# A change to a kernel

A Trainium2 kernel in raw Bass. Each change is traced through the code before it is run; then its result is given, and at the end why.

## The inputs

From the reference program:

~~~python
kernel_name = 'mk_vit_tower_d1_tok_img768_r4_5db87c'
~~~

The reference program's inputs, by name, type and shape:

~~~text
x: float32 [4, 3, 112, 112]
L0_tok_w: float32 [192, 3, 8, 8]
L0_tok_b: float32 [192]
L0_attn_qkv_w: float32 [576, 192]
L0_attn_qkv_b: float32 [576]
L0_attn_out_w: float32 [192, 192]
L0_attn_out_b: float32 [192]
L0_ffn_Wr: float32 [16, 192]
L0_ffn_W1: float32 [16, 192, 768]
L0_ffn_b1: float32 [16, 768]
L0_ffn_W2: float32 [16, 768, 192]
L0_ffn_b2: float32 [16, 192]
~~~

## The kernel

This version passes the check below. Parts that the changes do not touch are left out, as marked.

~~~python
from contextlib import ExitStack
import concourse.bass as bass
from concourse import mybir
F32 = mybir.dt.float32
BF16 = mybir.dt.bfloat16
U32 = mybir.dt.uint32
I32 = mybir.dt.int32
ALU = mybir.AluOpType
ACT = mybir.ActivationFunctionType
AX = mybir.AxisListType.X
P = 128
IMG = 4
TP = 98
NQ = 2 * TP
NT = 2 * IMG
TOK = NT * TP
D = 192
KC = 96
H, HD = 12, 16
PARTS = 3
STACK = (((0, 1, 2), (3, 4), (5,)), ((0, 3, 5), (1, 4), (2,)))
TILES = 3
XW, YW = 2 * NQ, NQ
LOW = 32
NE, FF = 16, 768
FC = FF // P
CAP = P
NOV = 12
ROW = D + 2
RING = 8
EOG = 4
LAST = NE - 1
W2R = FC * D + FC
HALF = P // 2
PAIRS = FC // 2
W1R = PAIRS * 3 * P
XS_LOADS = ((0, 4), (4, 10), (10, 16))
GATHERED, EARLY = 3, 2
GATHER_BANKS = (4, 6, 7)
COUNTS_BANK = 5
AWAKE = {("A1", 0): 2, ("A3", 1): 4, ("S2", 1): 6,
         ("N", 0): 3, ("N", 1): 3, ("N", 2): 3, ("N", 3): 3,
         ("D1", 3): 3, ("D2", 3): 1, ("D3", 3): 6, ("E1", 3): 1}
AWAKE_TOKENS = 6
AWAKE_GATHER = 2
AWAKE_VALUES = 3
WARM_SCALES = 2
GROUP = 4
PROBS = 2 * GROUP
MAGIC = 12582912.0
BIG = 65536.0
LARGE = 1e30
EPS = 1e-5
BANKS = (5, 6, 7)
FILL_HEAD, FILL_TAIL = 4, 0
C_ID, C_MAGIC, C_EXPERT, C_E128, C_THR, C_TRI16, C_OVC, C_I12, C_LT = 0, 128, 140, 156, 172, 178, 434, 450, 462
C_PICK = C_LT + TP
C_N = C_PICK + H
def schedule():
    order = [(kind, 0, 0) for kind in ("A1", "A2", "A3", "S1", "S2")]
    order += [(kind, 1, 0) for kind in ("A1", "A2", "A3", "S1", "S2")]
    beside = {0: ("A1", 2), 2: ("A2", 2), 4: ("A3", 2), 6: ("S1", 2), 8: ("S2", 2)}
    for s in range(H):
        order.append(("B", 0, s))
# ... lines 65 to 78 left out
        done = 0
# ... lines 80 to 89 left out
def vit_block(nc, xp, wtok, tokb, wqkv, wout, wr, w1, w2, b2, consts, out):
    order = schedule()
    piece, free_from, users = {}, {bank: 0 for bank in BANKS}, {bank: 0 for bank in BANKS}
    for at, (kind, b, _) in enumerate(order):
        if kind in ("B", "C", "L", "G", "Q", "V", "S1", "S2", "R"):
            continue
        for i in range(2 if kind in ("A2", "D1") else 1):
            bank = min(BANKS, key=lambda x: free_from[x])
            if (kind, b) == ("E3", IMG - 1):
# ... lines 99 to 101 left out
            users[bank] += 1
            free_from[bank] = (order.index(("S2", b, 0)) if kind == "A2" else at) + 1
    with ExitStack() as ctx:
        def sb(name, shape, dt=F32):
            return ctx.enter_context(nc.sbuf_tensor(name, shape, dt))
        def sem(name):
            return ctx.enter_context(nc.semaphore(name))
        ps = ctx.enter_context(nc.psum_tensor("ps", [P, 8, 512], F32))
        halves_out = nc.dram_tensor("halves_out", (2 * TOK + (EOG + 1) * CAP, D), F32, kind="Internal").ap()
        slots = nc.dram_tensor("slots", ((NE + NOV) * CAP, ROW), F32, kind="Internal").ap()
        parts_out = nc.dram_tensor("parts_out", (IMG, PARTS, 2 * D, NQ), BF16, kind="Internal").ap()
        con = sb("con", [P, C_N])
        x_sb = sb("x_sb", [TP, 2 * TOK])
        warm = sb("warm", [P, 2])
        xq = sb("xq", [KC, 2, TOK], BF16)
        wt_sb = sb("wt_sb", [KC, 2 * D])
        wtq = sb("wtq", [KC, 2, D], BF16)
        amax = sb("amax", [KC, 2])
        qs = sb("qs", [2, 4])
        sc = sb("sc", [P, 5])
        ones = sb("ones", [P, P])
        onesb = sb("onesb", [TP, TP], BF16)
        ltb = sb("ltb", [TP, TP], BF16)
        wqkv_sb = sb("wqkv_sb", [P, 2, 3 * D])
        wo_sb = sb("wo_sb", [P, 2, D])
        wr_sb = sb("wr_sb", [P, 2, NE])
        minus = sb("minus", [P, P], BF16)
        rowb = sb("rowb", [TP, D])
        h = sb("h", [TP, NT, D])
        stats = sb("stats", [TP, NT, 6])
        mv = sb("mv", [TP, NT, 2])
        rstd = sb("rstd", [TP, NT])
        var = sb("var", [TP, NT])
        power = sb("power", [TP, NT])
        xn1 = sb("xn1", [TP, NT, D])
        xnT = sb("xnT", [P, 2, NQ])
        token_room = sb("token_room", [P, TOK])
        pick_room = sb("pick_room", [P, TOK + 2])
        parts = sb("parts", [P, PARTS, TILES * NQ], BF16)
        room = sb("room", [P, 3 * H * NQ])
        qst, kst = (room[:, 3 * H * NQ // 2 * i:3 * H * NQ // 2 * (i + 1)].bitcast(BF16)
                    .rearrange("p (b h n) -> p b h n", b=3, h=H) for i in range(2))
        vaug = sb("vaug", [TP, 3, 2, H, 32])
# ... lines 145 to 179 left out
        def view(width):
            taken[0] += width
            return room[:, taken[0] - width:taken[0]]
        xs = view(NE * ROW).rearrange("p (e c) -> p e c", e=NE)
        xsT = view(9 * CAP).rearrange("p (b k n) -> p b k n", b=3, k=3)
# ... lines 185 to 189 left out
        token_no = token_room[:, :]
        slot_int, slot_no = token_room[0:TP, 0:CAP].bitcast(I32), token_room[0:TP, CAP:2 * CAP]
        at_slot = prob_more[:, 0:(IMG - EARLY) * 2 * GATHERED * CAP].rearrange("p (t n) -> p t n",
                                                                               t=(IMG - EARLY) * 2)
        one_hot, last_id = pick_room[:, 0:TOK], pick_room[:, TOK:TOK + 2]
        split_in = [x_sb[:, 0:NT * D].rearrange("p (t d) -> p t d", t=NT), h]
        extra_cmp = view(NE * NE)[0:TP, :]
        extra_e = view(3 * NE)[0:TP, :].rearrange("p (i e) -> p i e", i=3)
        extra_val = view(2 * NT * NE)[0:TP, :].rearrange("p (i t e) -> p i t e", i=2, t=NT)
        extra_sel = view(2 * NT * NE)[0:TP, :].rearrange("p (k t e) -> p k t e", k=2, t=NT)
        extra_slotf = view(2 * NT)[0:TP, :].rearrange("p (k t) -> p k t", k=2)
        extra_slot = view(2 * NT)[0:TP, :].bitcast(U32).rearrange("p (k t) -> p k t", k=2)
        extra_idf = view(NOV + 1)[0:1, :]
        extra_id = view(NOV + 1)[0:1, :].bitcast(I32)
        ident = con[:, C_ID:C_ID + P]
        con_in, x_in, wt_in, small_in, row_in, pad_in = (sem(n) for n in
            ("con_in", "x_in", "wt_in", "small_in", "row_in", "pad_in"))
        ring_in = [sem(f"ring_in{i}") for i in range(RING)]
        scales_ready, clipped, weights_quantised = sem("scales_ready"), sem("clipped"), sem("weights_quantised")
        dve_link, pool_link = sem("dve_link"), sem("pool_link")
        pool_set = sem("pool_set")
        padded = sem("padded")
        amax_ready, amax_turned, scale_diag, scale_spread, quantised = (sem(n) for n in
            ("amax_ready", "amax_turned", "scale_diag", "scale_spread", "quantised"))
        tok_done, h_ready, xn1_ready = sem("tok_done"), sem("h_ready"), sem("xn1_ready")
        misc_ready = sem("misc_ready")
        bank_read = {bank: sem(f"bank_read{bank}") for bank in BANKS}
        var_ready, rstd_ready = sem("var_ready"), sem("rstd_ready")
        part_ready, rest_ready, stack_in = sem("part_ready"), sem("rest_ready"), sem("stack_in")
        part_stored = [sem(f"part_stored{p}") for p in range(PARTS)]
        vaug_ready, minus_ready, ltb_ready, copied = (sem(n) for n in ("vaug_ready", "minus_ready", "ltb_ready", "copied"))
        mxp_ready, pick_ready, rows_zeroed = sem("mxp_ready"), sem("pick_ready"), sem("rows_zeroed")
        s_done, mx_ready = sem("s_done"), sem("mx_ready")
        st_done, exp_done, pv_done, oT_ready = (sem(n) for n in ("st_done", "exp_done", "pv_done", "oT_ready"))
        xn2_ready, lexp_ready, mask_ready, slot_ready, base_ready, rows_ready = (sem(n) for n in
            ("xn2_ready", "lexp_ready", "mask_ready", "slot_ready", "base_ready", "rows_ready"))
        halves_zeroed, scattered = sem("halves_zeroed"), sem("scattered")
        xs_in = [sem(f"xs_in{i}") for i in range(len(XS_LOADS))]
        t_done, xsT_ready, w1_done, gelu_done, w2_done, eo_ready, eog_ready = (sem(n) for n in
            ("t_done", "xsT_ready", "w1_done", "gelu_done", "w2_done", "eo_ready", "eog_ready"))
        added = [sem(f"added{i}") for i in range(EOG)]
        numbered, ids_known, chosen = sem("numbered"), sem("ids_known"), sem("chosen")
        halves_in = [sem(f"halves_in{c}") for c in range(IMG // 2)]
        last_sum, picked, summed, both_ready, out_ready, out_done = (sem(n) for n in
            ("last_sum", "picked", "summed", "both_ready", "out_ready", "out_done"))
        acc_ready, counted, counts_read, extra_known, extra_scattered = (sem(n) for n in
            ("acc_ready", "counted", "counts_read", "extra_known", "extra_scattered"))
        numbers_set, numbers_ready, outside_ready, within_ready, at_slot_ready, early_in = (sem(n) for n in
# ... lines 238 to 243 left out
        def load_of(e):
            return next(i for i, (first, end) in enumerate(XS_LOADS) if first <= e < end)
        block = ctx.enter_context(nc.Block())
        def bank_of(kind, b, i=0):
            return piece[kind, b, i][0]
        def bank_is_free(pe, kind, b, i=0):
            bank, turn, _ = piece[kind, b, i]
            if turn:
                pe.wait_ge(bank_read[bank], turn)
        def prob(n):
            return probs[n // GROUP % 2][:, n % GROUP]
        def computed(eng, kind, b, i=0):
            eng.wait_ge(misc_ready, piece[kind, b, i][2] + 1)
        def read_out(eng, kind, b, i=0):
            bank, turn, _ = piece[kind, b, i]
            eng.wait_ge(bank_read[bank], turn + 1)
        def freed_by(kind, b, i=0):
            return bank_read[piece[kind, b, i][0]]
        def hidden_block(e, m):
            return ps[:, 2 * (e % 2) + m % 2, CAP * (m // 2):CAP * (m // 2 + 1)]
        def extra_hidden_block(m):
            return ps[:, 6 + m % 2, CAP * (m // 2):CAP * (m // 2 + 1)]
        summed_halves = ps[:, 4, 0:D], ps[:, 5, 0:D]
        extra_summed_halves = ps[:, 0, 0:D], ps[:, 1, 0:D]
        def turned_in(bank):
            return ps[:, bank:bank + 2, 0:CAP].rearrange("p h (k n) -> p k h n", k=2)
        def extra_tiles(eng):
            eng.wait_ge(extra_known, 1)
            return eng.value_load(extra_id[0:1, NOV:NOV + 1], min_val=0, max_val=NOV)
        def later_tiles(eng, n, tile):
            with eng.If(n > 1):
                with eng.Fori(1, NOV) as i:
                    with eng.If(i < n):
                        tile(i)
        def bring_half(eng, k):
            for i in range(EOG):
                eng.wait_ge(added[i], 16 * len(range(i, LAST, EOG)))
            eng.wait_ge(extras_out, 1)
            eng.wait_ge(base_ready, IMG)
            for c in range(0, IMG, 2):
                at = TOK * k + NQ * c
                eng.dma_start(split_in[k][:, 2 * c:2 * c + 4, :],
                              halves_out[at:at + 2 * NQ, :].rearrange("(t p) d -> p t d", p=TP)
                              ).then_inc(halves_in[c // 2], 16)
        def store_out(eng, c):
            eng.wait_ge(out_ready, c + 1)
            eng.dma_start(out[NQ * c:NQ * (c + 1), :].rearrange("(t p) d -> p t d", p=TP),
                          base[:, 2 * c:2 * c + 2, :]).then_inc(out_done, 16)
        @block.sync
        def _(sp):
            sp.dma_start(x_sb[0:KC, :], xp).then_inc(x_in, 16)
            sp.dma_start(wt_sb[:, :], wtok).then_inc(wt_in, 16)
            sp.dma_start(wqkv_sb[:, :, :], wqkv).then_inc(small_in, 16)
            sp.dma_start(wo_sb[:, :, :], wout).then_inc(small_in, 16)
            sp.dma_start(wr_sb[:, :, :], wr).then_inc(small_in, 16)
            def load_first(e):
                r = e % RING
                sp.dma_start(ring1[:, r, :], w1[e]).then_inc(ring_in[r], 16)
            def load_second(e):
                r = e % RING
                sp.dma_start(ring2[:, r, :], w2[e]).then_inc(ring_in[r], 16)
                sp.dma_start(ringb[:, r, :], b2[e:e + 1, :].to_broadcast([P, D])).then_inc(ring_in[r], 16)
            def store_parts(b):
                for p in range(PARTS):
                    sp.wait_ge(part_ready, 2 * PARTS * b + 2 * p + 2)
                    sp.dma_start(parts_out[b, p].rearrange("(t p) n -> p t n", p=P),
                                 parts[:, p, :].rearrange("p (t n) -> p t n", t=TILES)).then_inc(part_stored[p], 16)
            def load_stacks(b):
                for p in range(PARTS):
                    sp.wait_ge(part_stored[p], 16 * (b + 1))
                    for i, stack in ((0, qst), (1, kst)):
                        for row in STACK[i][p]:
                            sp.dma_start(stack[HD * row:HD * (row + 1), b % 3, :, :],
                                         parts_out[b, p, D * i:D * (i + 1), :].rearrange("(f h) n -> f h n", h=H)
                                         ).then_inc(stack_in, 16)
            for kind, b, s in order:
                if kind == "S2":
                    store_parts(b)
                if kind == "S2" and b < 3:
                    load_stacks(b)
                if kind == "R":
                    sp.wait_ge(st_done, H * (b - 2))
                    load_stacks(b)
                if kind == "C" and s % 3 == 1:
                    sp.wait_ge(st_done, H * b + s)
                    if s % 2:
                        load_first(2 * b + s // 6)
                    else:
                        load_second(2 * b + s // 6)
                if kind == "E1" and b == 0:
                    sp.dma_start(halves_out[0:2 * TOK, :].rearrange("(t p) d -> p t d", p=TP),
                                 padrow[0:TP, 0, 0:D].unsqueeze(1).to_broadcast([TP, 2 * NT, D])
                                 ).then_inc(halves_zeroed, 16)
# ... lines 337 to 348 left out
            def load_extra(i):
                e = sp.value_load(extra_id[0:1, bass.ds(i, 1)], min_val=0, max_val=NE - 1)
                sp.dma_start(ring1[:, 0, :], w1[bass.ds(e, 1), :, :].rearrange("e p f -> (e p) f")
                             ).then_inc(extra_in, 16)
                sp.dma_start(ring2[:, 0, :], w2[bass.ds(e, 1), :, :].rearrange("e p f -> (e p) f")
                             ).then_inc(extra_in, 16)
                sp.dma_start(ringb[:, 0, :], b2[bass.ds(e, 1), :].to_broadcast([P, D])).then_inc(extra_in, 16)
                sp.dma_start(xs[:, 0, :], slots[bass.ds(i * CAP + NE * CAP, CAP), :]).then_inc(extra_in, 16)
# ... lines 357 to 362 left out
            def extra_tile(i):
                sp.wait_ge(extra_added, 16 * i)
                load_extra(i)
# ... lines 366 to 370 left out
        def image(ap, b):
            return ap.rearrange("p (k n) -> p k n", k=2)[:, :, NQ * b:NQ * (b + 1)]
        @block.gpsimd
        def _(pool):
            nc.gpsimd.iota(tokid[:, :, :], pattern=[[TOK, 2], [TP, NT]], base=0,
                           channel_multiplier=1).then_inc(pool_link, 1)
            nc.gpsimd.memset(padrow[:, :, 0:ROW - 1], 0.0).then_inc(pool_link, 1)
            nc.gpsimd.iota(padrow[:, :, ROW - 1:ROW].bitcast(U32), pattern=[[CAP, EOG + 1], [0, 1]], base=2 * TOK,
                           channel_multiplier=1).then_inc(pool_set, 1)
            pool.wait_ge(pool_link, 1)
            for k in range(2):
                nc.gpsimd.tensor_copy(rows[k][:, :, ROW - 1:ROW].bitcast(U32),
                                      tokid[:, k, :].unsqueeze(2)).then_inc(pool_set, 1)
            nc.gpsimd.memset(vaug[:, :, :, :, HD:32], 1.0).then_inc(pool_set, 1)
            nc.gpsimd.memset(power[:, :], -0.5).then_inc(pool_set, 1)
            nc.gpsimd.iota(slot_int, pattern=[[1, CAP]], base=0, channel_multiplier=0).then_inc(numbers_set, 1)
            pool.wait_ge(pool_set, 5)
            nc.gpsimd.memset(mxp[:, :, :], 0.0).then_inc(padded, 1)
            pool.wait_ge(padded, 1)
            for pad in (xnT, oTT, xn2T):
                nc.gpsimd.memset(pad[KC:P, :, :], 1.0).then_inc(padded, 1)
            pool.wait_ge(padded, 4)
            nc.gpsimd.memset(room[KC:P, :], 0.0).then_inc(rows_zeroed, 1)
            pool.wait_ge(rows_zeroed, 1)
            def root(tiles, count):
                pool.wait_ge(var_ready, count)
                some = slice(tiles[0], tiles[-1] + 1)
                nc.gpsimd.tensor_tensor(rstd[:, some], var[:, some], power[:, some], ALU.pow).then_inc(rstd_ready, 1)
            pool_links = [2]
            def link(ins):
                pool_links[0] += 1
                ins.then_inc(pool_link, 1)
                pool.wait_ge(pool_link, pool_links[0])
            def scatter(b):
                if b == 0:
                    pool.wait_ge(pad_in, 16 * (EOG + 1))
                    pool.wait_ge(pool_set, 3)
                if b == EARLY:
                    pool.wait_ge(early_in, 16)
                pool.wait_ge(rows_ready, b + 1)
                pool.wait_ge(gates_ready, b + 1)
                pool.wait_ge(slot_ready, b + 1)
                for i in range(2):
                    for k in range(2):
                        nc.gpsimd.indirect_dma_start(
                            slots, bass.IndirectOffsetOnAxis(slotu[:, b, k, i:i + 1], axis=0),
                            rows[k][:, 2 * b + i, :], None,
# ... lines 418 to 420 left out
            for kind, b, _ in order:
# ... lines 422 to 425 left out
                if kind == "E3":
                    pool.wait_ge(mask_ready, b + 1)
                    link(nc.gpsimd.tensor_tensor(acc[:, b + 1, :], acc[:, b, :], maskb[:, 0, :], ALU.add))
                    nc.gpsimd.tensor_tensor(acc[:, b + 1, :], acc[:, b + 1, :], maskb[:, 1, :],
                                            ALU.add).then_inc(acc_ready, 1)
                    if b == IMG - 1:
                        scatter(b)
            pool.wait_ge(halves_zeroed, 16)
            for e in range(LAST):
                pool.wait_ge(eog_ready, e + 1)
                nc.gpsimd.indirect_dma_start(
                    halves_out, bass.IndirectOffsetOnAxis(xs[:, e, ROW - 1:ROW].bitcast(U32), axis=0),
# ... lines 438 to 450 left out
            def extra_tile(i):
                pool.wait_ge(extra_out, i + 1)
                pool.sem_inc(extra_seen, 1)
                nc.gpsimd.indirect_dma_start(
                    halves_out, bass.IndirectOffsetOnAxis(xs[:, 0, ROW - 1:ROW].bitcast(U32), axis=0),
                    eog[:, EOG, :], None).then_inc(extra_added, 16)
                pool.wait_ge(extra_added, 16 * i + 16)
            with pool.If(n > 0):
                extra_tile(0)
            later_tiles(pool, n, extra_tile)
            pool.sem_inc(extras_out, 1)
        def bring_group(act, group):
            act.wait_ge(pv_done, group + 1)
            b = group // 3
            if b >= 2:
                computed(act, "D1", b - 2, 1)
            nc.scalar.copy(oT[:, b % 2, group % 3, :],
                           ps[:, 4, 0:NQ]).then_inc(oT_ready, 1)
        @block.scalar
        def _(act):
            act.dma_start(con[:, :], consts).then_inc(con_in, 16)
            act.wait_ge(pool_link, 2)
            nc.scalar.activation(warm[:, 0:1], padrow[:, 0, 0:1], ACT.Exp)
            act.dma_start(rowb[:, :], tokb.to_broadcast([TP, D])).then_inc(row_in, 16)
            act.wait_ge(pool_set, 1)
            for i in range(EOG):
                act.dma_start(slots[0:NE * CAP, :].rearrange("(t i p) c -> i p t c", i=EOG, p=CAP)[i],
                              padrow[:, i, :].unsqueeze(1).to_broadcast([P, NE // EOG, ROW])).then_inc(pad_in, 16)
            act.dma_start(slots[NE * CAP:(NE + NOV) * CAP, :].rearrange("(t p) c -> p t c", p=CAP),
                          padrow[:, EOG, :].unsqueeze(1).to_broadcast([P, NOV, ROW])).then_inc(pad_in, 16)
            act.wait_ge(con_in, 16)
            nc.scalar.copy(ltb[:, :], con[0:TP, C_LT:C_LT + TP]).then_inc(ltb_ready, 1)
            nc.scalar.activation(minus[:, :], ident, ACT.Copy, scale=-1.0).then_inc(minus_ready, 1)
            nc.scalar.copy(pick, con[:, C_PICK:C_PICK + H].unsqueeze(2).to_broadcast([P, H, TP])).then_inc(pick_ready, 1)
            for b in range(IMG):
                act.wait_ge(clipped, b + 1)
                nc.scalar.activation(xq[:, :, NQ * b:NQ * (b + 1)], image(x_sb[0:KC, :], b), ACT.Identity,
                                     bias=con[0:KC, C_MAGIC:C_MAGIC + 1]).then_inc(quantised, 1)
            def take_parts(b, p):
                for i, (at, width) in enumerate(((0, XW), (XW, YW))):
                    if p == 0:
                        computed(act, "A2", b, i)
                        if b:
                            for q in range(PARTS):
                                act.wait_ge(part_stored[q], 16 * b)
                    else:
                        act.wait_ge(rest_ready, 2 * (PARTS - 1) * b + 2 * (p - 1) + i + 1)
                    nc.scalar.copy(parts[:, p, at:at + width],
                                   ps[:, bank_of("A2", b, i), 0:width]).then_inc(part_ready, 1)
                    if p == PARTS - 1:
                        act.wait_ge(part_ready, 2 * PARTS * b + 2 * p + i + 1)
                        act.sem_inc(freed_by("A2", b, i), 1)
            for kind, b, s in order:
                if kind in ("A1", "D2", "E1"):
                    pb = ps[0:KC, bank_of(kind, b), 0:2 * NQ].rearrange("p (k n) -> p k n", k=2)
                    computed(act, kind, b)
                if kind == "A1":
                    if b:
                        computed(act, "A3", b - 1)
                    nc.scalar.copy(xnT[0:KC, :, :], pb).then_inc(freed_by(kind, b), 1)
                if kind in ("A2", "S1", "S2"):
                    take_parts(b, ("A2", "S1", "S2").index(kind))
                if kind == "A3":
                    computed(act, kind, b)
                    if b == 0:
                        act.wait_ge(pool_set, 4)
                    if b >= 3:
                        act.wait_ge(pv_done, H // GROUP * (b - 2))
                    nc.scalar.copy(vaug[:, b % 3, :, :, 0:HD],
                                   ps[0:TP, bank_of(kind, b), 0:2 * D].rearrange("p (t h d) -> p t h d", t=2, h=H)
                                   ).then_inc(freed_by(kind, b), 1)
                if kind == "C":
                    n = H * b + s
                    act.wait_ge(st_done, n + 1)
                    if n >= PROBS:
                        act.wait_ge(pv_done, n // GROUP - 1)
                    nc.scalar.activation(prob(n),
                                         ps[0:TP, 2 + n % 2, 0:2 * NQ].rearrange("p (k n) -> p k n", k=2),
                                         ACT.Exp, scale=HD ** -0.5).then_inc(exp_done, 1)
                    if n % GROUP == GROUP - 1 and n >= GROUP:
                        bring_group(act, n // GROUP - 1)
# ... lines 532 to 550 left out
            def extra_first(i):
                for p in range(PARTS):
                    act.wait_ge(part_stored[p], 16 * IMG)
                act.wait_ge(extra_w1, 2 * i + 2)
                for m in range(FC):
                    nc.scalar.activation(extra_hT[:, m, :], extra_hidden_block(m), ACT.Gelu,
                                         bias=ring2[:, 0, FC * D + m:FC * D + m + 1]).then_inc(extra_gelu, 1)
            def later_tile(i):
                extra_first(i)
                act.wait_ge(extra_w2, 2 * i + 2)
                nc.scalar.copy(warm[0:1, 1:2], con[0:1, 0:1])
# ... lines 562 to 575 left out
            later_tiles(act, n, later_tile)
            bring_half(act, 1)
            for c in range(1, IMG, 2):
                store_out(act, c)
        @block.vector
        def _(dve):
            links = [0]
            def link(ins):
                links[0] += 1
                ins.then_inc(dve_link, 1)
                dve.wait_ge(dve_link, links[0])
            V = nc.vector
            link(V.memset(ones[:, :], 1.0))
            link(V.memset(acc[:, 0, :], 0.0))
            link(V.memset(onesb[:, :], 1.0))
            dve.wait_ge(con_in, 16)
            dve.wait_ge(wt_in, 16)
            V.tensor_reduce(amax[:, 1:2], wt_sb[:, :], AX, ALU.max,
                            apply_absolute_value=True).then_inc(amax_ready, 1)
            dve.wait_ge(x_in, 16)
            V.tensor_reduce(amax[:, 0:1], x_sb[0:KC, :], AX, ALU.max,
                            apply_absolute_value=True).then_inc(amax_ready, 1)
            dve.wait_ge(amax_turned, 1)
            link(V.tensor_reduce(qs[:, 0:1], ps[0:2, 5, 0:KC], AX, ALU.max))
            link(V.tensor_scalar(qs[:, 1:2], qs[:, 0:1], 1e-8, 1.0 / 127.0, ALU.max, ALU.mult))
            V.tensor_scalar(qs[:, 2:4], con[0:2, C_ID:C_ID + 2], qs[:, 1:2], None, ALU.mult).then_inc(scale_diag, 1)
            dve.wait_ge(scale_spread, 1)
            link(V.tensor_copy(sc[:, 0:2], ps[:, 5, 256:258]))
            link(V.tensor_tensor(sc[:, 2:3], sc[:, 0:1], sc[:, 1:2], ALU.mult))
            V.reciprocal(sc[:, 3:5], sc[:, 0:2]).then_inc(scales_ready, 1)
            dve.wait_ge(scales_ready, 1)
            halves = wt_sb[:, :].rearrange("p (k n) -> p k n", k=2)
            V.tensor_scalar(halves, halves, sc[0:KC, 4:5], 127.0, ALU.mult, ALU.min).then_inc(dve_link, 1)
            links[0] += 1
            for b in range(IMG):
                V.tensor_scalar(image(x_sb[0:KC, :], b), image(x_sb[0:KC, :], b), sc[0:KC, 3:4], 127.0,
                                ALU.mult, ALU.min).then_inc(dve_link, 1)
                links[0] += 1
                if b == 0:
                    dve.wait_ge(dve_link, links[0] - 1)
                    link(V.tensor_scalar(halves, halves, -127.0, MAGIC, ALU.max, ALU.add))
                    V.tensor_scalar(wtq[:, :, :], halves, MAGIC, None, ALU.subtract).then_inc(weights_quantised, 1)
                else:
                    dve.wait_ge(dve_link, links[0])
                V.tensor_scalar(image(x_sb[0:KC, :], b), image(x_sb[0:KC, :], b), -127.0, MAGIC,
                                ALU.max, ALU.add).then_inc(clipped, 1)
            def embed(b):
                dve.wait_ge(tok_done, b + 1)
                V.scalar_tensor_tensor(h[:, 2 * b:2 * b + 2, :],
                                       ps[0:TP, b, 0:2 * D].rearrange("p (t d) -> p t d", t=2), sc[0:TP, 2:3],
                                       rowb[:, :].unsqueeze(1).to_broadcast([TP, 2, D]),
                                       ALU.mult, ALU.add).then_inc(h_ready, 1)
            def moments(tiles):
                for t in tiles:
                    last = V.bn_stats(stats[:, t, :], h[:, t, :])
                link(last)
                for t in tiles:
                    last = V.bn_aggr(mv[:, t, :], stats[:, t, :])
                link(last)
                some = slice(tiles[0], tiles[-1] + 1)
                V.tensor_scalar(var[:, some], mv[:, some, 1], EPS, None, ALU.add).then_inc(var_ready, 1)
            def normalise(tiles, dst, done):
                for t in tiles:
                    V.tensor_scalar(dst[:, t, 0:D], h[:, t, :], mv[:, t, 0:1], rstd[:, t:t + 1],
                                    ALU.subtract, ALU.mult).then_inc(done, 1)
            def over_experts(ap):
                return ap.unsqueeze(2).to_broadcast([TP, 2, NE])
            def constant(c):
                return con[0:TP, c:c + NE].unsqueeze(1).to_broadcast([TP, 2, NE])
# ... lines 645 to 668 left out
            def weigh(b):
                t2 = slice(2 * b, 2 * b + 2)
                dve.wait_ge(lexp_ready, b + 1)
                link(V.tensor_reduce(lsum[:, :], lexp[:, :, :], AX, ALU.add))
                link(V.reciprocal(rows[0][:, t2, D:D + 1], lsum[:, :].unsqueeze(2)))
                dve.wait_ge(second_ready, b + 1)
                V.tensor_tensor(rows[1][:, t2, D:D + 1], rows[0][:, t2, D:D + 1], second_exp[:, :].unsqueeze(2),
                                ALU.mult).then_inc(gates_ready, 1)
            def ranks_of(b):
                return ps[0:TP, bank_of("E3", b), 0:2 * NE].rearrange("p (t e) -> p t e", t=2)
            def rank_within(b):
                dve.wait_ge(outside_ready, b - EARLY + 1)
                V.tensor_tensor(within[:, b - EARLY, :, :], ranks_of(b), outside[:, b - EARLY, :, :],
                                ALU.add).then_inc(within_ready, 1)
            def mark_slots(b, e):
                dve.wait_ge(within_ready, b - EARLY + 1)
                for i in range(2):
                    V.tensor_scalar(at_slot[:, 2 * (b - EARLY) + i, CAP * e:CAP * (e + 1)], slot_no,
                                    within[:, b - EARLY, i, e:e + 1], None, ALU.is_equal).then_inc(at_slot_ready, 1)
            def read_ranks(b):
                t2 = slice(2 * b, 2 * b + 2)
                ranks = ranks_of(b)
                link(V.tensor_scalar(big[:, :, :], ranks, float(CAP), BIG, ALU.is_ge, ALU.mult))
                V.tensor_tensor(rkv[:, t2, :], ranks, constant(C_E128), ALU.add).then_inc(freed_by("E3", b), 1)
            def place(b):
                t2 = slice(2 * b, 2 * b + 2)
                read_out(dve, "E3", b)
                link(V.tensor_tensor(big[:, :, :], big[:, :, :], rkv[:, t2, :], ALU.add))
                for k in range(2):
                    last = V.tensor_tensor(sel[:, k, :, :], oh[:, k, t2, :], big[:, :, :], ALU.mult)
                link(last)
                link(V.tensor_reduce(slotf[:, b, :, :], sel[:, :, :, :], AX, ALU.add))
                V.tensor_copy(slotu[:, b, :, :], slotf[:, b, :, :]).then_inc(slot_ready, 1)
            def first_norm(b):
                dve.wait_ge(rstd_ready, b + 1)
                normalise(range(2 * b, 2 * b + 2), xn1, xn1_ready)
            dve.wait_ge(row_in, 16)
            for b in range(IMG):
                embed(b)
# ... lines 708 to 714 left out
            for kind, b, i in order:
                if kind == "B":
# ... lines 717 to 720 left out
                    V.tensor_reduce(mx[:, i // 6, 2 * (i % 6):2 * (i % 6) + 2],
                                    ps[0:TP, n % 2, 0:2 * NQ].rearrange("p (h n) -> p h n", h=2),
                                    AX, ALU.max).then_inc(mx_ready, 1)
                if kind == "N":
                    computed(dve, kind, b)
# ... lines 726 to 766 left out
                if kind == "E3":
# ... lines 768 to 773 left out
                    if b < IMG - 1:
                        place(b)
            def spread(slot, turned, done):
                to = xsT[:, slot, :, :]
                if len(turned.shape) == 4:
                    to = to.rearrange("p k (h n) -> p k h n", h=2)
                V.tensor_copy(to[:, 0:2], turned).then_inc(done, 1)
                V.tensor_copy(to[0:HALF, 2], turned[HALF:P, 1]).then_inc(done, 1)
                V.tensor_copy(to[HALF:P, 2], turned[0:HALF, 0]).then_inc(done, 1)
            def bring_tokens(e):
                dve.wait_ge(t_done, 2 * e + 2)
                if e >= 2:
                    dve.wait_ge(w1_done, 2 * (e - 1))
                if e < GATHERED:
                    gathered = ps[:, GATHER_BANKS[e], 0:2 * CAP].rearrange("p (k n) -> p k n", k=2)
                    spread(e % 2, gathered, xsT_ready)
                else:
                    spread(e % 2, turned_in(6), xsT_ready)
# ... lines 792 to 809 left out
                def all_tiles(ap):
                    return ap.unsqueeze(1).to_broadcast([TP, NT, NE])
# ... lines 812 to 829 left out
            def bring_extra(i):
                dve.wait_ge(extra_turned, i + 1)
                spread(2, ps[:, 2, 0:2 * CAP].rearrange("p (k n) -> p k n", k=2), extra_x)
            def add_bias(e):
                upper, lower = summed_halves
                dve.wait_ge(w2_done, 2 * e + 2)
                dve.wait_ge(ring_in[e % RING], 48 * (e // RING + 1))
                link(V.tensor_tensor(eo[:, e % 2, :], upper, ringb[:, e % RING, :], ALU.add))
                return V.tensor_tensor(eo[:, e % 2, :], eo[:, e % 2, :], lower, ALU.add)
            def extra_tile(i):
                upper, lower = extra_summed_halves
                dve.wait_ge(eog_ready, LAST)
                dve.wait_ge(extra_w2, 2 * i + 2)
                V.tensor_tensor(eo[:, 0, :], upper, ringb[:, 0, :], ALU.add).then_inc(extra_sum, 1)
                dve.wait_ge(extra_sum, 2 * i + 1)
                V.tensor_tensor(eo[:, 0, :], eo[:, 0, :], lower, ALU.add).then_inc(extra_sum, 1)
                dve.wait_ge(extra_sum, 2 * i + 2)
                V.tensor_scalar(eog[:, EOG, :], eo[:, 0, :], xs[:, 0, D:D + 1], None,
                                ALU.mult).then_inc(extra_out, 1)
            def later_tile(i):
                bring_extra(i)
                extra_tile(i)
            def pick_last():
                dve.wait_ge(numbered, 1)
                dve.wait_ge(xs_in[load_of(LAST)], 16)
                V.tensor_copy(one_hot, token_no.bitcast(I32)).then_inc(ids_known, 1)
                link(V.tensor_copy(last_id[:, 0:1], xs[:, LAST, ROW - 1:ROW].bitcast(U32)))
                link(V.tensor_scalar(last_id[:, 1:2], last_id[:, 0:1], float(TOK), float(-TOK), ALU.is_ge, ALU.mult))
                link(V.tensor_tensor(last_id[:, 0:1], last_id[:, 0:1], last_id[:, 1:2], ALU.add))
                dve.wait_ge(ids_known, 1)
                V.tensor_scalar(one_hot, one_hot, last_id[:, 0:1], xs[:, LAST, D:D + 1],
                                ALU.is_equal, ALU.mult).then_inc(chosen, 1)
# ... lines 862 to 904 left out
                V.tensor_tensor(split_in[0][:, two, :], split_in[0][:, two, :], split_in[1][:, two, :],
                                ALU.add).then_inc(both_ready, 1)
                dve.wait_ge(summed, c + 1)
                dve.wait_ge(both_ready, c + 1)
                V.tensor_tensor(base[:, two, :], base[:, two, :], split_in[0][:, two, :],
                                ALU.add).then_inc(out_ready, 1)
        @block.tensor
        def _(pe):
            mm, tr = nc.tensor.matmul, nc.tensor.transpose
            def stay_awake(count, bank):
                for _ in range(count):
                    mm(ps[:, bank, :], con[:, 0:64].bitcast(BF16), con[:, 0:256].bitcast(BF16), start=True, stop=True)
            def warm_up(columns):
                mm(ps[:, 7, 0:columns], ones[:, :], con[:, 0:columns], start=True, stop=True)
            pe.wait_ge(con_in, 16)
            pe.wait_ge(amax_ready, 2)
            tr(ps[0:2, 5, 0:KC], amax[:, :], ident[0:KC, 0:KC]).then_inc(amax_turned, 1)
            pe.wait_ge(scale_diag, 1)
            mm(ps[:, 5, 256:258], ones[0:2, :], qs[:, 2:4], start=True, stop=True).then_inc(scale_spread, 1)
            for _ in range(WARM_SCALES):
                warm_up(4 * P)
            pe.wait_ge(weights_quantised, 1)
            for t in range(NT):
                if t % 2 == 0:
                    if t:
                        warm_up(P)
                    pe.wait_ge(quantised, t // 2 + 1)
                for k in range(2):
                    last = mm(ps[0:TP, t // 2, D * (t % 2):D * (t % 2 + 1)], xq[:, k, TP * t:TP * (t + 1)],
                              wtq[:, k, :], start=(k == 0), stop=(k == 1))
                if t % 2:
                    last.then_inc(tok_done, 1)
            stay_awake(AWAKE_TOKENS, FILL_HEAD)
            pe.wait_ge(small_in, 48)
            pe.wait_ge(padded, 4)
            pe.wait_ge(minus_ready, 1)
# ... lines 941 to 957 left out
            def turned_scores(n):
                b, s = divmod(n, H)
                if n >= 2:
                    pe.wait_ge(exp_done, n - 1)
                for kt in range(2):
                    mm(ps[0:TP, 2 + n % 2, NQ * kt:NQ * (kt + 1)],
                       kst[:, b % 3, s, TP * kt:TP * (kt + 1)], qst[:, b % 3, s, :],
                       start=(kt == 0), stop=False, skip_group_check=True)
            def gather_early(e):
                bank = GATHER_BANKS[e]
                if bank in BANKS:
                    pe.wait_ge(bank_read[bank], users[bank])
                else:
                    pe.wait_ge(oT_ready, IMG * H // GROUP)
                pe.wait_ge(early_in, 16)
                for k in range(2):
                    mm(ps[:, bank, CAP * k:CAP * (k + 1)], xe[:, e, HALF * k:HALF * k + P], ident,
                       start=(k == 0), stop=False, skip_group_check=True)
            def gather_image(b, e):
                pe.wait_ge(at_slot_ready, 2 * (e + 1) if b == EARLY else 2 * (GATHERED + e + 1))
                for i in range(2):
                    for k in range(2):
# ... lines 980 to 985 left out
            for kind, b, s in order:
# ... lines 987 to 996 left out
                if kind == "A2":
                    read_out(pe, "A1", b)
                    for i, tiles in ((0, (0, 1)), (1, (2,))):
                        bank_is_free(pe, kind, b, i)
                        for n, tile in enumerate(tiles):
                            for k in range(2):
                                last = mm(ps[:, bank_of(kind, b, i), NQ * n:NQ * (n + 1)],
                                          wqkv_sb[:, k, P * tile:P * (tile + 1)], xnT[:, k, :],
                                          start=(n == 0 and k == 0), stop=False, skip_group_check=True)
                        last.then_inc(misc_ready, 1)
                if kind in ("S1", "S2"):
                    p = ("S1", "S2").index(kind)
                    for i, (at, width) in enumerate(((0, XW), (XW, YW))):
                        pe.wait_ge(part_ready, 2 * PARTS * b + 2 * p + i + 1)
                        mm(ps[:, bank_of("A2", b, i), 0:width], minus[:, :], parts[:, p, at:at + width],
                           start=False, stop=(p == 1), skip_group_check=True).then_inc(rest_ready, 1)
                if kind == "A3":
                    for t in range(2):
                        for k in range(2):
                            last = mm(ps[0:TP, bank, D * t:D * (t + 1)], xnT[:, k, TP * t:TP * (t + 1)],
                                      wqkv_sb[:, k, 2 * D:3 * D], start=(k == 0), stop=(k == 1))
                    last.then_inc(misc_ready, 1)
                if kind == "B":
                    n = H * b + s
                    if s == 0:
                        pe.wait_ge(stack_in, 16 * 12 * (b + 1))
                    if n == 0:
                        pe.wait_ge(h_ready, IMG)
                        pe.wait_ge(rows_zeroed, 1)
                    if n >= 2:
                        pe.wait_ge(mx_ready, n - 1)
                    qt = s // 6
                    for j in range(2):
                        hd = 2 * (s % 6) + j
                        last = mm(ps[0:TP, n % 2, NQ * j:NQ * (j + 1)], qst[:, b % 3, hd, TP * qt:TP * (qt + 1)],
                                  kst[:, b % 3, hd, :], start=True, stop=True)
                    last.then_inc(s_done, 1)
                if kind == "N":
                    turned_scores(H * b)
                    pe.wait_ge(mx_ready, H * (b + 1))
                    for t in range(2):
                        last = tr(ps[0:H, bank, TP * t:TP * (t + 1)], mx[:, t, :], ident[0:TP, 0:TP])
                    last.then_inc(misc_ready, 1)
                    turned_scores(H * b + 1)
                if kind == "C":
# ... lines 1042 to 1101 left out
                if kind == "E3":
# ... lines 1103 to 1109 left out
                    mm(ps[0:TP, bank, NE:2 * NE], onesb[:, :], acc[:, b, :], start=False,
                       stop=True).then_inc(misc_ready, 1)
            def count():
                pe.wait_ge(acc_ready, IMG)
                pe.wait_ge(bank_read[COUNTS_BANK], users[COUNTS_BANK])
                mm(ps[0:TP, COUNTS_BANK, 0:NE], onesb[:, :], acc[:, IMG, :], start=True, stop=True).then_inc(counted, 1)
            upper_lower = slice(0, HALF), slice(HALF, P)
            def turn(e, bank, done):
                for k in range(2):
                    for half, rows in enumerate(upper_lower):
                        last = tr(ps[:, bank + half, HALF * k:HALF * (k + 1)], xs[rows, e, HALF * k:HALF * k + P],
                                  ident[rows, rows])
                        if k:
                            last.then_inc(done, 1)
            def turn_tokens(e):
                pe.wait_ge(xs_in[load_of(e)], 16)
                pe.wait_ge(xsT_ready, 3 * e)
                turn(e, 6, t_done)
            def first(r, tokens, block, done, ready, count):
                for pair in range(PAIRS):
                    for k in range(3):
                        if pair == 0 and k != 1:
                            pe.wait_ge(ready, count - 2 + k)
                        for odd, rows in enumerate(upper_lower):
# ... lines 1134 to 1136 left out
                            if pair == PAIRS - 1 and k == 2:
                                last.then_inc(done, 1)
            def second(out_halves, hidden, r, m, done):
                for out_half, rows in zip(out_halves, upper_lower):
                    last = mm(out_half, hidden[rows, m, :], ring2[rows, r, D * m:D * (m + 1)],
                              start=(m == 0), stop=(m == FC - 1))
                    if m == FC - 1:
                        last.then_inc(done, 1)
            def turn_extra(i):
                pe.wait_ge(extra_in, 64 * i + 64)
                for k in range(2):
                    last = tr(ps[:, 2, CAP * k:CAP * (k + 1)], xs[:, 0, HALF * k:HALF * k + P], ident)
                last.then_inc(extra_turned, 1)
            def extra_first(i):
                first(0, xsT[:, 2, :, :], extra_hidden_block, extra_w1, extra_x, 3 * i + 3)
            def extra_second(i):
                pe.wait_ge(extra_gelu, FC * i + FC)
                for m in range(FC):
                    second(extra_summed_halves, extra_hT, 0, m, extra_w2)
            def later_tile(i):
                turn_extra(i)
                extra_first(i)
                extra_second(i)
            def first_layer(e):
                pe.wait_ge(ring_in[e % RING], 48 * (e // RING + 1))
                if e >= 2:
                    pe.wait_ge(gelu_done, FC * (e - 1))
                first(e % RING, xsT[:, e % 2, :, :], lambda m: hidden_block(e, m), w1_done, xsT_ready, 3 * (e + 1))
            def second_layer(e):
                if e == 0:
                    pe.wait_ge(counts_read, 1)
                else:
                    pe.wait_ge(eo_ready, e)
                for m in range(FC):
                    pe.wait_ge(gelu_done, FC * e + m + 1)
                    second(summed_halves, hT[:, e % 2, :, :], e % RING, m, w2_done)
# ... lines 1173 to 1229 left out
def kernel(**inputs):
# ... lines 1231 to 1235 left out
    def chunks(m):
        return m.reshape(2, KC, m.shape[1]).transpose(1, 0, 2)
    def padded(m, bias=0.0):
        rows = np.zeros((P, 2, m.shape[1]), np.float32)
        rows[0:KC] = chunks(m)
        rows[KC, 0] = bias
        return rows
# ... lines 1243 to 1252 left out
    data = {
        "xp": chunks(x).reshape(KC, 2 * TOK),
        "wtok": chunks(a["L0_tok_w"].reshape(D, D).T).reshape(KC, 2 * D),
        "tokb": a["L0_tok_b"].reshape(1, D),
        "wqkv": padded(qkv_w.T, qkv_b),
        "wout": padded(a["L0_attn_out_w"].T, a["L0_attn_out_b"]),
# ... lines 1259 to 1266 left out
    for name, v in data.items():
        v = np.ascontiguousarray(v)
        arrays[name] = v
        args.append(nc.dram_tensor(name, v.shape, mb.dt.from_np(v.dtype), kind="ExternalInput").ap())
    args.append(nc.dram_tensor("out", (TOK, D), mb.dt.float32, kind="ExternalOutput").ap())
# ... lines 1272 to 1275 left out
~~~

## The check

Each version is built for the chip and then run in the instruction-level simulator with its race detector on. The run must end, and the outputs must be finite and agree with the reference within bounds. A version can fail by a data race, a semaphore race, a deadlock, NaN or inf, wrong values, a read of memory that it has not written, or a refusal by the build. The simulator fills memory that was never written with NaN and refuses most reads of bytes that still belong to an earlier tile. The race detector takes semaphore waits and drains, with what follows from them, as order. Queue order serves between TensorE's matmuls and transposes, except in the row-tile case below; on another engine it does not order a compute instruction's write after an earlier compute instruction's read, whatever the distance. It also counts as data races, when nothing orders them, two engines on one PSUM bank and 32-partition quadrant, reads included; two matmuls from different row tiles of one tiling mode into one bank and quadrant; and two Pool instructions in which different Q7 cores both read or both write the same 16 partitions, the cores being counted from each operand's start partition. A wait on an engine's compute instruction covers its earlier compute instructions. Most reads of SBUF or PSUM bytes last written under another tensor's name are refused, padding included.

## Change 1, to the kernel above

~~~diff
--- before.py
+++ after.py
@@ -18,6 +18,7 @@
 KC = 96
 H, HD = 12, 16
 PARTS = 3
+ACT_LOADS = 5
 STACK = (((0, 1, 2), (3, 4), (5,)), ((0, 3, 5), (1, 4), (2,)))
 TILES = 3
 XW, YW = 2 * NQ, NQ
@@ -38,7 +39,7 @@
 GATHERED, EARLY = 3, 2
 GATHER_BANKS = (4, 6, 7)
 COUNTS_BANK = 5
-AWAKE = {("A1", 0): 2, ("A3", 1): 4, ("S2", 1): 6,
+AWAKE = {("A1", 0): 2, ("A3", 1): 4, ("S2", 1): 2,
          ("N", 0): 3, ("N", 1): 3, ("N", 2): 3, ("N", 3): 3,
          ("D1", 3): 3, ("D2", 3): 1, ("D3", 3): 6, ("E1", 3): 1}
 AWAKE_TOKENS = 6
@@ -116,7 +117,7 @@
         xq = sb("xq", [KC, 2, TOK], BF16)
         wt_sb = sb("wt_sb", [KC, 2 * D])
         wtq = sb("wtq", [KC, 2, D], BF16)
-        amax = sb("amax", [KC, 2])
+        amax = sb("amax", [KC, 4])
         qs = sb("qs", [2, 4])
         sc = sb("sc", [P, 5])
         ones = sb("ones", [P, P])
@@ -202,8 +203,9 @@
         extra_idf = view(NOV + 1)[0:1, :]
         extra_id = view(NOV + 1)[0:1, :].bitcast(I32)
         ident = con[:, C_ID:C_ID + P]
-        con_in, x_in, wt_in, small_in, row_in, pad_in = (sem(n) for n in
-            ("con_in", "x_in", "wt_in", "small_in", "row_in", "pad_in"))
+        x_in = [sem(f"x_in{k}") for k in range(2)]
+        con_in, wt_in, small_in, row_in, pad_in = (sem(n) for n in
+            ("con_in", "wt_in", "small_in", "row_in", "pad_in"))
         ring_in = [sem(f"ring_in{i}") for i in range(RING)]
         scales_ready, clipped, weights_quantised = sem("scales_ready"), sem("clipped"), sem("weights_quantised")
         dve_link, pool_link = sem("dve_link"), sem("pool_link")
@@ -215,10 +217,12 @@
         misc_ready = sem("misc_ready")
         bank_read = {bank: sem(f"bank_read{bank}") for bank in BANKS}
         var_ready, rstd_ready = sem("var_ready"), sem("rstd_ready")
-        part_ready, rest_ready, stack_in = sem("part_ready"), sem("rest_ready"), sem("stack_in")
+        part_ready, rest_ready, stack_in, first_in = (sem(n) for n in
+            ("part_ready", "rest_ready", "stack_in", "first_in"))
         part_stored = [sem(f"part_stored{p}") for p in range(PARTS)]
         vaug_ready, minus_ready, ltb_ready, copied = (sem(n) for n in ("vaug_ready", "minus_ready", "ltb_ready", "copied"))
         mxp_ready, pick_ready, rows_zeroed = sem("mxp_ready"), sem("pick_ready"), sem("rows_zeroed")
+        rows_cleared = sem("rows_cleared")
         s_done, mx_ready = sem("s_done"), sem("mx_ready")
         st_done, exp_done, pv_done, oT_ready = (sem(n) for n in ("st_done", "exp_done", "pv_done", "oT_ready"))
         xn2_ready, lexp_ready, mask_ready, slot_ready, base_ready, rows_ready = (sem(n) for n in
@@ -285,14 +289,20 @@
                 eng.dma_start(split_in[k][:, 2 * c:2 * c + 4, :],
                               halves_out[at:at + 2 * NQ, :].rearrange("(t p) d -> p t d", p=TP)
                               ).then_inc(halves_in[c // 2], 16)
+        def bring_stack(eng, b, p, i, row, done):
+            eng.dma_start((qst, kst)[i][HD * row:HD * (row + 1), b % 3, :, :],
+                          parts_out[b, p, D * i:D * (i + 1), :].rearrange("(f h) n -> f h n", h=H)).then_inc(done, 16)
+        def stack_rows(p):
+            return [(i, row) for i in range(2) for row in STACK[i][p]]
         def store_out(eng, c):
             eng.wait_ge(out_ready, c + 1)
             eng.dma_start(out[NQ * c:NQ * (c + 1), :].rearrange("(t p) d -> p t d", p=TP),
                           base[:, 2 * c:2 * c + 2, :]).then_inc(out_done, 16)
         @block.sync
         def _(sp):
-            sp.dma_start(x_sb[0:KC, :], xp).then_inc(x_in, 16)
             sp.dma_start(wt_sb[:, :], wtok).then_inc(wt_in, 16)
+            for k in range(2):
+                sp.dma_start(x_sb[0:KC, TOK * k:TOK * (k + 1)], xp[:, TOK * k:TOK * (k + 1)]).then_inc(x_in[k], 16)
             sp.dma_start(wqkv_sb[:, :, :], wqkv).then_inc(small_in, 16)
             sp.dma_start(wo_sb[:, :, :], wout).then_inc(small_in, 16)
             sp.dma_start(wr_sb[:, :, :], wr).then_inc(small_in, 16)
@@ -311,11 +321,8 @@
             def load_stacks(b):
                 for p in range(PARTS):
                     sp.wait_ge(part_stored[p], 16 * (b + 1))
-                    for i, stack in ((0, qst), (1, kst)):
-                        for row in STACK[i][p]:
-                            sp.dma_start(stack[HD * row:HD * (row + 1), b % 3, :, :],
-                                         parts_out[b, p, D * i:D * (i + 1), :].rearrange("(f h) n -> f h n", h=H)
-                                         ).then_inc(stack_in, 16)
+                    for i, row in stack_rows(p)[ACT_LOADS if b == p == 0 else 0:]:
+                        bring_stack(sp, b, p, i, row, stack_in)
             for kind, b, s in order:
                 if kind == "S2":
                     store_parts(b)
@@ -390,7 +397,7 @@
             for pad in (xnT, oTT, xn2T):
                 nc.gpsimd.memset(pad[KC:P, :, :], 1.0).then_inc(padded, 1)
             pool.wait_ge(padded, 4)
-            nc.gpsimd.memset(room[KC:P, :], 0.0).then_inc(rows_zeroed, 1)
+            nc.gpsimd.memset(room[KC:P, 3 * H * NQ // 2:3 * H * NQ], 0.0).then_inc(rows_zeroed, 1)
             pool.wait_ge(rows_zeroed, 1)
             def root(tiles, count):
                 pool.wait_ge(var_ready, count)
@@ -508,6 +515,10 @@
                     if b:
                         computed(act, "A3", b - 1)
                     nc.scalar.copy(xnT[0:KC, :, :], pb).then_inc(freed_by(kind, b), 1)
+                    if b == 1:
+                        act.wait_ge(part_stored[0], 16)
+                        for i, row in stack_rows(0)[:ACT_LOADS]:
+                            bring_stack(act, 0, 0, i, row, first_in)
                 if kind in ("A2", "S1", "S2"):
                     take_parts(b, ("A2", "S1", "S2").index(kind))
                 if kind == "A3":
@@ -588,15 +599,17 @@
             link(V.memset(ones[:, :], 1.0))
             link(V.memset(acc[:, 0, :], 0.0))
             link(V.memset(onesb[:, :], 1.0))
+            V.memset(room[KC:P, 0:3 * H * NQ // 2], 0.0).then_inc(rows_cleared, 1)
+            dve.wait_ge(wt_in, 16)
+            link(V.tensor_reduce(amax[:, 1:2], wt_sb[:, :], AX, ALU.max, apply_absolute_value=True))
+            V.tensor_copy(amax[:, 3:4], amax[:, 1:2]).then_inc(amax_ready, 1)
+            for k in range(2):
+                dve.wait_ge(x_in[k], 16)
+                V.tensor_reduce(amax[:, 2 * k:2 * k + 1], x_sb[0:KC, TOK * k:TOK * (k + 1)], AX, ALU.max,
+                                apply_absolute_value=True).then_inc(amax_ready, 1)
             dve.wait_ge(con_in, 16)
-            dve.wait_ge(wt_in, 16)
-            V.tensor_reduce(amax[:, 1:2], wt_sb[:, :], AX, ALU.max,
-                            apply_absolute_value=True).then_inc(amax_ready, 1)
-            dve.wait_ge(x_in, 16)
-            V.tensor_reduce(amax[:, 0:1], x_sb[0:KC, :], AX, ALU.max,
-                            apply_absolute_value=True).then_inc(amax_ready, 1)
-            dve.wait_ge(amax_turned, 1)
-            link(V.tensor_reduce(qs[:, 0:1], ps[0:2, 5, 0:KC], AX, ALU.max))
+            dve.wait_ge(amax_turned, 2)
+            link(V.tensor_reduce(qs[:, 0:1], ps[0:2, 5, 0:2 * KC], AX, ALU.max))
             link(V.tensor_scalar(qs[:, 1:2], qs[:, 0:1], 1e-8, 1.0 / 127.0, ALU.max, ALU.mult))
             V.tensor_scalar(qs[:, 2:4], con[0:2, C_ID:C_ID + 2], qs[:, 1:2], None, ALU.mult).then_inc(scale_diag, 1)
             dve.wait_ge(scale_spread, 1)
@@ -917,8 +930,9 @@
             def warm_up(columns):
                 mm(ps[:, 7, 0:columns], ones[:, :], con[:, 0:columns], start=True, stop=True)
             pe.wait_ge(con_in, 16)
-            pe.wait_ge(amax_ready, 2)
-            tr(ps[0:2, 5, 0:KC], amax[:, :], ident[0:KC, 0:KC]).then_inc(amax_turned, 1)
+            for k in range(2):
+                pe.wait_ge(amax_ready, k + 2)
+                tr(ps[0:2, 5, KC * k:KC * (k + 1)], amax[:, 2 * k:2 * k + 2], ident[0:KC, 0:KC]).then_inc(amax_turned, 1)
             pe.wait_ge(scale_diag, 1)
             mm(ps[:, 5, 256:258], ones[0:2, :], qs[:, 2:4], start=True, stop=True).then_inc(scale_spread, 1)
             for _ in range(WARM_SCALES):
@@ -1019,10 +1033,12 @@
                 if kind == "B":
                     n = H * b + s
                     if s == 0:
-                        pe.wait_ge(stack_in, 16 * 12 * (b + 1))
+                        pe.wait_ge(stack_in, 16 * (12 * (b + 1) - ACT_LOADS))
                     if n == 0:
+                        pe.wait_ge(first_in, 16 * ACT_LOADS)
                         pe.wait_ge(h_ready, IMG)
                         pe.wait_ge(rows_zeroed, 1)
+                        pe.wait_ge(rows_cleared, 1)
                     if n >= 2:
                         pe.wait_ge(mx_ready, n - 1)
                     qt = s // 6
~~~

### Trace

1. The diff in order:
- `ACT_LOADS = 5` is new, and `AWAKE["S2", 1]` goes from 6 to 2 filler matmuls.
- `amax` grows from [96, 2] to [96, 4].
- `x_in` becomes a list of two semaphores. `first_in` and `rows_cleared` are new.
- `bring_stack` and `stack_rows` are new helpers.
- SP loads `wt_sb` first, then `x_sb` in two column halves.
- `load_stacks` skips five rows when b = p = 0.
- Pool's memset of `room[KC:P]` covers only the upper half of the columns.
- ACT issues five stack loads after the `A1` copy of image 1.
- DVE clears the lower half of `room[KC:P]`, computes three maxima and one copy, waits for `con_in` later, and reduces 192 columns of bank 5.
- PE makes two transposes into bank 5, and its waits at `B` change.

2. Filler count. `stay_awake` writes matmuls with start and stop set and carries no semaphore increment. Fewer of them removes no signal. The call at S2 is in left-out lines. The constant alters only how long PE stays busy.

3. Space. `amax` adds 8 bytes per partition. The total cannot be formed because allocations are left out. Three more semaphores are created; the printed lists hold roughly a hundred, and the Trainium skill gives 256 per NeuronCore.

4. Loads of x. TOK = 2·4·98 = 784, so the halves are columns 0:784 and 784:1568 of `xp`, which is [96, 1568]. They tile the old transfer exactly. Half k increments `x_in[k]` to 16, and DVE waits `dve.wait_ge(x_in[k], 16)` before reducing the same columns. With one semaphore per half, neither wait can be met by the other load.

5. Does the changed `amax` layout give the right scales? Column 1 is max|wt|, column 3 its copy, column 0 the maximum of x's first half and column 2 of its second. Transpose k takes `amax[:, 2 * k:2 * k + 2]`, so row 0 receives x and row 1 receives wt, in columns 96k to 96k+95. The reduction over `ps[0:2, 5, 0:2 * KC]` gives the overall x maximum on row 0 and the wt maximum on row 1, as `qs` expects.

6. Order around `amax`. The wt reduction is wrapped in `link`, so DVE waits before the copy reads column 1. `amax_ready` is 1 after the copy, 2 after half 0, 3 after half 1, all from DVE. PE waits `k + 2`: 2 before columns 0:2, 3 before columns 2:4. While PE reads columns 0:2, DVE may write column 2, which is different memory.

7. Bank 5. Could DVE read while PE writes? DVE waits `amax_turned` 2, both increments coming from PE transposes. PE's next write there, columns 256:258, follows `scale_diag`, which follows the linked read. The second transpose may clear accumulate bits over the bank, but the Trainium skill's PSUM page says that clears bits, not data, so columns 0:96 survive. All 192 columns read were written.

8. In-place writes on DVE after reads. `halves` and the x images are rewritten after the reductions read them. The wait on `amax_turned` 2 follows PE's wait on `amax_ready` 3, so both x reductions and the wt work are complete. That orders these write-after-read pairs.

9. Moved `con_in` wait. The three memsets, the room memset and the reductions do not touch `con`. DVE's first read is `con[0:2, C_ID:C_ID + 2]`, after the wait. PE has its own wait for the identity.

10. Clearing `room`. Its width is 3·12·196 = 7056 fp32. DVE clears 0:3528 and Pool 3528:7056, both on partitions 96:128. `qst` occupies the first half and `kst` the second, so every bottom row that PE contracts is zero. The two memsets share no byte. The start partition is 96 for 32 partitions, as before. PE waits both `rows_zeroed` and `rows_cleared` before the first `B`.

11. Later aliases of the lower half: `xs` is at 0:3104 and `xsT` straddles 3104:4256. Could one be written before DVE's memset is known complete? PE's score work follows `rows_cleared`, and late users depend on the attention results. DVE itself consumes scores and tokens after that. The exact waits of the `xs` loads are left out; what they inherit from PE now includes both clears.

12. Row split. `stack_rows(0)` is (0,0), (0,1), (0,2), (1,0), (1,3), (1,5). ACT takes the first five and SP takes (1,5). Parts 1 and 2 have three rows each, so SP issues 1+3+3 = 7 for image 0 and 12 for each later image. PE's `16 * (12 * (b + 1) - 5)` gives 112 at b = 0, 304 at b = 1, 688 at b = 3. These equal the totals issued, and the five ACT loads reach 80 on `first_in`.

13. Can image 1's SP loads meet image 0's wait of 112? They can be issued before `B` 0, since S2 of image 1 precedes it. Both sets come from SP on `stack_in`. The Trainium skill warns that DMA completion is not FIFO, so the issue order alone does not settle this. Previously the same stream had a threshold of 192 after twelve loads; now it has 112 after seven, in the same issue order. The change puts ACT's loads on `first_in`, so no second issuing queue mixes into that count; the form of the stream is unchanged from code that passed the detector.

14. ACT's wait and source. ACT waits `part_stored[0]` 16, so the DRAM part is stored before it is read. Image 1's store to that semaphore needs `part_ready` 8, which ACT produces later, so it cannot meet this wait. SP's image 0 store needs `part_ready` values that ACT already produced. No cycle appears.

15. Destinations. The ACT loads write partitions 0:80 of disjoint 16-row blocks below 96, slot 0, shape [16, 12, 196] on both sides. The memsets stay above 96. Image 3 reuses slot 0 only after `st_done` 12, which follows PE's wait on `first_in`. An ACT-issued plain copy is legal.

16. Weighing. No certain fault appears. The riskiest new access is ACT's stack loading, read by PE at `B` 0; `pe.wait_ge(first_in, 16 * ACT_LOADS)` closes it. The residual risks are the `stack_in` stream and unseen uses of renamed or moved signals. A pass is forecast.

Verdict before the run: it passes the check (chance of passing: 86 in 100).

### Result

The version passed the check.

## Why change 1 passed

A near version failed with a data race:

~~~text
RaceCondition: Serialization hazard (Pool instruction with Q7 core 0 writing SBUF partitions 96-111 then Pool instruction with Q7 core 6 writing SBUF partitions 96-111): the earlier instruction is Pool instruction #18 and engine Pool is only synchronized with Pool instructions through #17 when the current instruction issues; two Q7 cores both reading, or both writing, the same 16 SBUF partitions at the same time can corrupt data and hang the Pool engine (seen on trn2 hardware). Make the Pool engine wait for the earlier instruction's completion before it issues the current one.
Earlier instruction:
[cut]
~~~

From that version to this one:

~~~diff
--- before.py
+++ after.py
@@ -223,4 +223,5 @@
         vaug_ready, minus_ready, ltb_ready, copied = (sem(n) for n in ("vaug_ready", "minus_ready", "ltb_ready", "copied"))
         mxp_ready, pick_ready, rows_zeroed = sem("mxp_ready"), sem("pick_ready"), sem("rows_zeroed")
+        rows_cleared = sem("rows_cleared")
         s_done, mx_ready = sem("s_done"), sem("mx_ready")
         st_done, exp_done, pv_done, oT_ready = (sem(n) for n in ("st_done", "exp_done", "pv_done", "oT_ready"))
@@ -398,4 +399,5 @@
             pool.wait_ge(padded, 4)
             nc.gpsimd.memset(room[KC:P, 3 * H * NQ // 2:3 * H * NQ], 0.0).then_inc(rows_zeroed, 1)
+            pool.wait_ge(rows_zeroed, 1)
             def root(tiles, count):
                 pool.wait_ge(var_ready, count)
@@ -598,5 +600,5 @@
             link(V.memset(acc[:, 0, :], 0.0))
             link(V.memset(onesb[:, :], 1.0))
-            V.memset(room[KC:P, 0:3 * H * NQ // 2], 0.0).then_inc(rows_zeroed, 1)
+            V.memset(room[KC:P, 0:3 * H * NQ // 2], 0.0).then_inc(rows_cleared, 1)
             dve.wait_ge(wt_in, 16)
             link(V.tensor_reduce(amax[:, 1:2], wt_sb[:, :], AX, ALU.max, apply_absolute_value=True))
@@ -1036,5 +1038,6 @@
                         pe.wait_ge(first_in, 16 * ACT_LOADS)
                         pe.wait_ge(h_ready, IMG)
-                        pe.wait_ge(rows_zeroed, 2)
+                        pe.wait_ge(rows_zeroed, 1)
+                        pe.wait_ge(rows_cleared, 1)
                     if n >= 2:
                         pe.wait_ge(mx_ready, n - 1)
~~~

The riskiest place is Pool's narrowed clear, `room[KC:P, 3 * H * NQ // 2:3 * H * NQ]`. The operand starts at partition 96, so by the message Q7 core 0 writes partitions 96-111. A Pool operand starting at partition 0 has core 6 on those partitions, as in the message's second instruction. The first printed candidate is `root`, likely the pair's second half: it writes `rstd`, 98 partitions from 0. Its `pool.wait_ge(var_ready, count)` waits for DVE, not for the memset.

`pool.wait_ge(rows_zeroed, 1)` closes this. Only Pool's memset increments `rows_zeroed`, so a value of 1 proves that memset complete before any later Pool instruction. The near version lacked the wait, and DVE's clear incremented the same semaphore. Its message says Pool was synchronized only through #17 while #18 was the earlier instruction. Restoring the wait alone on the shared semaphore was not run; by the code, DVE's increment could then have met it. `rows_cleared` removes that, and PE waits on both.

The deciding rule, that two cores may not both write the same 16 partitions unordered, comes from the check and the message. The Trainium skill adds that consecutive Pool instructions are no barrier between the cores.

The trace in hindsight. The forecast was right, but the trace never tested the place where this split broke. Step 10 looked at the two memsets' bytes, their start partition and PE's waits; Pool's own wait and the core numbering were not examined. Step 12 is false in "Parts 1 and 2 have three rows each": by `STACK`, part 1 has four rows and part 2 has two. SP therefore issues 1+4+2 loads, so the total of seven and the thresholds built on it hold.

Step 15 is false in "The ACT loads write partitions 0:80": the five rows are `qst` 0:48 and `kst` 0:16 and 48:64.

Step 11 rested on left-out lines, since the start value of `taken` and the `xs` loads are not printed. The pass settles, for the detector, the amax order, bank 5 and the split loads.

To carry over. When a clear is split between Pool and another engine, check that Pool is still ordered after its own memset, by an explicit drain or a wait that the other engine's increment cannot meet in its place, if a later Pool instruction's output starts at a different partition and another core writes the same 16 partitions.
